# A change to a kernel

A Trainium2 kernel in Tile for eight cores. Each change is traced through the code before it is run; then its result is given, and at the end why.

## The inputs

From the reference program:

~~~python
kernel_name = 'mk_conv_preact_d1_conv_nchw8_9882b9'
_drawn_inputs = setup_float32
def setup_float32(seed: int = 0):
    np.random.seed(seed)
    _w = jnp.asarray
    def _rec_inputs():
        import jax
        import jax.numpy as jnp
        _gk = jax.random.key(0)
        x = -0.000125 + 0.9999 * jax.random.normal(jax.random.fold_in(_gk, 1), (32, 8, 256, 512), jnp.float32)
        return x
    x = _rec_inputs()
    def _L0_conv_setup():
        import jax, jax.numpy as jnp
        import numpy as np
        T, B, N, D = (32, 8, 256, 512)
        TAU = 2.0
        VTH = 1.0
        ALPHA = 4.0
        def _spike(v):
            s = jax.nn.sigmoid(ALPHA * v)
            return s + jax.lax.stop_gradient((v > 0).astype(v.dtype) - s)
        key = jax.random.key(0)
        k0, k1, k2 = jax.random.split(key, 3)
        scale = 1.0 / np.sqrt(D)
        return {'x': jax.random.normal(k0, (T, B, N, D), jnp.float32), 'tr_mx': jnp.zeros((B, N, D), jnp.float32), 'W_lif': jax.random.normal(k1, (D, D), jnp.float32) * scale, 'b_lif': jnp.zeros((D,), jnp.float32), 'W_rec': jax.random.normal(k2, (D, D), jnp.float32) * scale, 'b_rec': jnp.zeros((D,), jnp.float32)}
    _L0_conv_all = _L0_conv_setup()
    _L0_conv_in = {k: v for k, v in _L0_conv_all.items() if k in ('tr_mx', 'W_lif', 'b_lif', 'W_rec', 'b_rec', )}
    del _L0_conv_all
    return {
        "x": x,
        "L0_conv_tr_mx": _L0_conv_in["tr_mx"],
        "L0_conv_W_lif": _L0_conv_in["W_lif"],
        "L0_conv_b_lif": _L0_conv_in["b_lif"],
        "L0_conv_W_rec": _L0_conv_in["W_rec"],
        "L0_conv_b_rec": _L0_conv_in["b_rec"],
    }
def setup_float32(seed=0):
    import zlib
    import numpy as np
    out = dict(_drawn_inputs(seed))
    spreads = {'L0_conv_tr_mx': (0.0, 0.587), 'L0_conv_b_lif': (0.0, 0.1), 'L0_conv_b_rec': (0.0, 0.1)}
    factors = {}
    for name, (base, spread) in spreads.items():
        noise = np.random.default_rng([zlib.crc32(name.encode()), seed]).standard_normal(out[name].shape)
        drawn = base * np.exp(spread * noise) if base else spread * noise
        out[name] = jnp.asarray(drawn.astype(out[name].dtype))
    for name, factor in factors.items():
        out[name] = (out[name] * factor).astype(out[name].dtype)
    return out
def setup_inputs():
    return {k: jnp.asarray(v).astype(jnp.bfloat16) for k, v in setup_float32(0).items()}
~~~

## The kernel

This version passes the check below.

~~~python
import ml_dtypes
import numpy as np
from concourse import bass, mybir
from concourse.libnrt import (
    PhysicalAddress,
    get_dma_mask_from_physical,
    logical_to_physical_core_id,
)
A = mybir.AluOpType
AF = mybir.ActivationFunctionType
ET = mybir.EngineType
BF = mybir.dt.bfloat16
F32 = mybir.dt.float32
T, B, N, D = 32, 8, 256, 512
NARM = 256
RING = 5
EARLY = 12
CHUNK = 4
BATCHES = [1, 1, 1, 1, 2, 2, 2, 2, 4, 8, 8]
LOCAL = 4
SUMMED = 6
def input_shard_spec():
    return {
        "x": (None, ("core_a", "core_b"), None, None),
        "L0_conv_tr_mx": (("core_a", "core_b", "hbm"), None, None),
    }
def _consts():
    c = np.zeros((128, 40), np.float32)
    c[:, 0:32] = 2.0 ** np.arange(32)[None, :]
    c[:, 32] = 1.0
    c[65, 33] = -1.0
    return c
def _constb():
    c = np.zeros((128, 384), np.float32)
    c[:, 0:128] = np.eye(128)
    c[:, [128 + 64, 128 + 65, 128 + 96]] = -1.0
    c[:, [256 + 0, 256 + 32]] = 1.0
    return c.astype(ml_dtypes.bfloat16)
def _sel():
    s = np.zeros((8, 8, 128), np.float32)
    for r in range(8):
        s[r, 2 * (r // 2) : 2 * (r // 2) + 2, :] = 1.0 / (2 * N * D)
    return s.reshape(64, 128)
def kernel(tc, ins, outs):
    nc = tc.nc
    x, out = ins["x"], outs[0]
    consts = nc.inline_tensor(_consts(), name="gn_consts")
    constb = nc.inline_tensor(_constb(), name="gn_constb")
    seld = nc.inline_tensor(_sel(), name="gn_sel")
    pid = nc.sync.partition_id()
    own = pid % 2
    batch_of, starts = {}, []
    t0 = 0
    for j, n in enumerate(BATCHES):
        starts.append(t0)
        for t in range(t0, t0 + n):
            batch_of[t] = j
        t0 += n
    with (
        tc.tile_pool(name="const", bufs=1) as cp,
        tc.tile_pool(name="work", bufs=2) as wp,
        tc.tile_pool(name="pst", bufs=1, space=bass.MemoryType.PSUM) as pst,
        tc.tile_pool(name="ps1", bufs=2, space=bass.MemoryType.PSUM) as ps1,
        tc.tile_pool(name="ps2", bufs=2, space=bass.MemoryType.PSUM) as ps2,
        tc.tile_pool(name="pss", bufs=1, space=bass.MemoryType.PSUM) as pss,
    ):
        ring = [cp.tile([128, 8, 2 * D], BF, name=f"ring{i}") for i in range(RING)]
        recvs = {j: cp.tile([8, 2 * n], F32, name=f"recv{j}") for j, n in enumerate(BATCHES) if starts[j] >= LOCAL}
        xs, xo = {}, {}
        cst = cp.tile([128, 40], F32, name="cst")
        onesn = cp.tile([128, 128], F32, name="onesn")
        half = cp.tile([128, 32], F32, name="half")
        cbf = cp.tile([128, 384], BF, name="cbf")
        sel = cp.tile([8, 128], F32, name="sel")
        wl = cp.tile([128, 4, D], BF, name="wl")
        wr = cp.tile([128, 4, D], BF, name="wr")
        bl = cp.tile([1, D], BF, name="bl")
        br = cp.tile([128, 2, D], BF, name="br")
        lst = cp.tile([128, D], BF, name="lst")
        warm = cp.tile([128, 512], BF, name="warm")
        ident = cbf[:, 0:128]
        for t in range(T):
            xs[t] = cp.tile([128, 2 * D], BF, name=f"x{t}")
        chunks = [list(range(t, min(T, t + CHUNK))) for t in range(EARLY, T, CHUNK)]
        def load_x(t):
            src = x[t, bass.ds(own, 1)].rearrange("o (p q) d -> p (o q d)", q=2)
            nc.sync.dma_start(out=xs[t][:], in_=src)
        def load_other(t):
            src = x[t, bass.ds(1 - own, 1)].rearrange("o (p q) d -> p (o q d)", q=2)
            xo[t] = wp.tile([128, 2 * D], BF, name=f"xo{t}", tag="xo", bufs=4)
            nc.sync.dma_start(out=xo[t][:], in_=src)
        with (
            tc.collective(
                replica_groups=[list(range(8))],
                shared_outs=[r[:] for r in ring] + [r[:] for r in recvs.values()] + [xs[t][:] for t in range(EARLY, T)],
                sems=len(BATCHES) + 2 * RING + 1 + len(chunks),
            ) as cc,
            tc.manual_schedule(),
        ):
            st_sems = cc.sems[: len(BATCHES)]
            arr_sems = cc.sems[len(BATCHES) : len(BATCHES) + RING]
            credits = cc.sems[len(BATCHES) + RING : len(BATCHES) + 2 * RING]
            told = cc.sems[len(BATCHES) + 2 * RING]
            fed = cc.sems[len(BATCHES) + 2 * RING + 1 :]
            parts = {}
            negm, rstd, rs2, R = {}, {}, {}, {}
            def part(j, o=""):
                if (j, o) not in parts:
                    parts[j, o] = cp.tile([128, 2 * BATCHES[j]], F32, name=f"part{o}{j}")
                return parts[j, o]
            def add_up(t, src, o="", on_dve=False):
                j = batch_of[t]
                i = t - starts[j]
                p = part(j, o)[:, i : i + 1]
                if on_dve:
                    jd = wp.tile([128, 2 * D], BF, name="jd", bufs=1)
                    nc.vector.tensor_scalar(jd[:], src[:], 1.0, 0.0, op0=A.mult, op1=A.add, accum_out=p)
                else:
                    ja = wp.tile([128, 2 * D], BF, name="ja", bufs=1)
                    nc.scalar.activation(ja[:], src[:], AF.Identity, accum_out=p)
            def square_up(t, src, o=""):
                j = batch_of[t]
                n, i = BATCHES[j], t - starts[j]
                ja = wp.tile([128, 2 * D], BF, name="ja", bufs=1)
                nc.scalar.activation(ja[:], src[:], AF.Square, accum_out=part(j, o)[:, n + i : n + i + 1])
            def stats_send(j):
                n = BATCHES[j]
                loc = pss.tile([1, 2 * n], F32, name="loc", tag="st")
                nc.tensor.matmul(loc[:], cst[:, 32:33], part(j)[:], start=True, stop=True)
                mine = cp.tile([1, 2 * n], F32, name=f"mine{j}")
                nc.scalar.copy(mine[:], loc[:])
                inc = cc.remote_dma_broadcast_einops(
                    recvs[j][:], mine[:], remote_sem=st_sems[j], repeat="R p f -> S (R p) f"
                )
                cc.wait_inc(st_sems[j], inc, acquire=[recvs[j][:]])
            def stats_finish(j):
                n, s0 = BATCHES[j], starts[j]
                tot = pss.tile([128, 2 * n], F32, name="tot", tag="st")
                if s0 < LOCAL:
                    nc.tensor.matmul(tot[:], onesn[:], part(j)[:], start=True, stop=False)
                    nc.tensor.matmul(tot[:], onesn[:], part(j, "o")[:], start=False, stop=True)
                else:
                    nc.tensor.matmul(tot[:], sel[:], recvs[j][:], start=True, stop=True)
                ms = cp.tile([128, 2 * n], F32, name=f"ms{j}")
                m, e2 = ms[:, 0:n], ms[:, n : 2 * n]
                nm = cp.tile([128, n], F32, name=f"nm{j}")
                ve = cp.tile([128, n], F32, name=f"ve{j}")
                rd = cp.tile([128, n], F32, name=f"rd{j}")
                r2 = cp.tile([128, n], F32, name=f"r2{j}")
                sd = cp.tile([128, n], F32, name=f"sd{j}")
                rr = cp.tile([128, n], BF, name=f"rr{j}")
                for i in range(n):
                    t = s0 + i
                    negm[t] = nm[:, i : i + 1]
                    rstd[t] = rd[:, i : i + 1]
                    rs2[t] = r2[:, i : i + 1]
                    R[t] = rr[:, i : i + 1]
                nc.vector.tensor_copy(ms[:], tot[:])
                yield
                nc.vector.scalar_tensor_tensor(ve[:], m, -1.0, m, op0=A.mult, op1=A.mult)
                nc.vector.tensor_scalar(nm[:], m, -1.0, None, op0=A.mult)
                yield
                nc.vector.tensor_tensor(ve[:], ve[:], e2, op=A.add)
                nc.vector.tensor_copy(rr[64:128, :], ms[64:128, 0:n])
                yield
                nc.vector.tensor_scalar(ve[:], ve[:], 0.0, 1e-5, op0=A.max, op1=A.add)
                nc.vector.tensor_tensor(rr[96:128, :], ms[96:128, 0:n], rr[96:128, :], op=A.subtract)
                nc.gpsimd.tensor_tensor(rd[:], ve[:], half[:, 0:n], op=A.pow)
                yield
                nc.vector.tensor_tensor(sd[:], ve[:], rd[:], op=A.mult)
                nc.vector.tensor_tensor(r2[:], rd[:], cst[:, s0 : s0 + n], op=A.mult)
                yield
                nc.vector.tensor_copy(rr[0:64, :], sd[0:64, :])
                yield
                nc.vector.tensor_tensor(rr[32:64, :], sd[32:64, :], rr[32:64, :], op=A.subtract)
            pending = []
            def small(k=1):
                for _ in range(k):
                    while pending:
                        try:
                            next(pending[0])
                            break
                        except StopIteration:
                            pending.pop(0)
            xT, xm, p1, g = {}, {}, {}, {}
            state = {}
            def transposed(src):
                pt = pst.tile([128, 4, 256], BF, name="pt")
                for k in range(4):
                    for q in range(2):
                        nc.tensor.transpose(
                            pt[:, k, q * 128 : (q + 1) * 128], src[:, q * D + k * 128 : q * D + (k + 1) * 128], ident
                        )
                return pt
            def first(t):
                pt = transposed(xs[t])
                xT[t] = wp.tile([128, 4, 256], BF, name="xT", bufs=5)
                if t == 0:
                    nc.vector.tensor_scalar(
                        xT[t][:], pt[:], 1.0, 0.0, op0=A.mult, op1=A.add, accum_out=part(0)[:, 0:1]
                    )
                elif t < SUMMED:
                    i = t - starts[batch_of[t]]
                    nc.scalar.activation(
                        xT[t][:], pt[:], AF.Identity, accum_out=part(batch_of[t])[:, i : i + 1]
                    )
                else:
                    nc.scalar.activation(xT[t][:], pt[:], AF.Copy)
            def center(t):
                xm[t] = wp.tile([128, 4, 256], BF, name="xm")
                nc.scalar.activation(xm[t][:], xT[t][:], AF.Identity, bias=negm[t])
            def shifted(t):
                nc.gpsimd.tensor_tensor(xs[t][:], xs[t][:], br[:].rearrange("p q d -> p (q d)"), op=A.add)
            def product_raw(t, part=range(4)):
                if t not in p1:
                    p1[t] = ps1.tile([128, 4, 256], F32, name="p1")
                for e in part:
                    for k in range(4):
                        nc.tensor.matmul(
                            p1[t][:, e, :],
                            wl[:, k, e * 128 : (e + 1) * 128],
                            xT[t][:, k, :],
                            start=(k == 0 and e % 2 == 0),
                            stop=False,
                        )
            def product_bias(t):
                for e in range(4):
                    nc.tensor.matmul(
                        p1[t][:, e, :],
                        lst[:, e * 128 : (e + 1) * 128],
                        R[t].broadcast_to([128, 256]),
                        start=False,
                        stop=(e % 2 == 1),
                    )
            def charge(t):
                Y = wp.tile([128, 4, 256], F32, name="Y", bufs=1)
                nc.vector.scalar_tensor_tensor(Y[:], p1[t][:], rs2[t], state["u"][:], op0=A.mult, op1=A.add)
                state["Y"] = Y
            def gate(t):
                g[t] = wp.tile([128, 4, 256], BF, name="g")
                nc.vector.scalar_tensor_tensor(
                    g[t][:], state["Y"][:], float(2.0 ** (t + 1)), xm[t][:], op0=A.is_le, op1=A.mult
                )
            def reset(t):
                u = wp.tile([128, 4, 256], F32, name="u")
                nc.vector.scalar_tensor_tensor(
                    u[:], state["Y"][:], float(2.0 ** (t + 1)), state["Y"][:], op0=A.is_le, op1=A.mult
                )
                state["u"] = u
            p2s = {}
            def second(t):
                for q in range(2):
                    p2 = ps2.tile([128, D], F32, name="p2")
                    for k in range(4):
                        nc.tensor.matmul(
                            p2[:], g[t][:, k, q * 128 : (q + 1) * 128], wr[:, k, :], start=(k == 0), stop=(k == 3)
                        )
                    p2s[t, q] = p2
            def final(t, q):
                nc.vector.scalar_tensor_tensor(
                    ring[t % RING][:, 0, q * D : (q + 1) * D],
                    p2s.pop((t, q))[:],
                    rstd[t],
                    xs[t][:, q * D : (q + 1) * D],
                    op0=A.mult,
                    op1=A.add,
                )
            def phys(lg, r, par):
                return PhysicalAddress.from_phys(logical_to_physical_core_id(lg - lg % 8 + r, par, trn_type="TRN2"))
            def engines_for(me, peers):
                masks = {i: get_dma_mask_from_physical(me.phys, peers[i].phys) for i in range(1, 8)}
                engs = {}
                for i in sorted(masks, key=lambda i: bin(masks[i]).count("1")):
                    engs[i] = next(e for e in range(16) if masks[i] >> e & 1 and e not in engs.values())
                return engs
            feeds = {2 * c + 2: c for c in range(len(chunks))}
            def ship(t):
                s, nxt = t % RING, (t + 1) % RING
                slot = ring[s]
                for arm in tc.SwitchCoreId([ET.Pool], n=NARM):
                    lg, par = arm.logical, arm.node_id_4 & 1
                    r = lg % 8
                    peers = [phys(lg, i, par) for i in range(8)]
                    c = feeds.get(t)
                    if c is not None and r == 1:
                        mask = get_dma_mask_from_physical(arm.pa.phys, peers[0].phys)
                        for i in chunks[c]:
                            cc.remote_dma(
                                xs[i][:],
                                xo[i][:],
                                remote_sem=fed[c],
                                pid=peers[0].pnc,
                                routing_id=peers[0].rid,
                                dma_engine_mask=mask,
                            )
                    if c is not None and r == 0:
                        mask = get_dma_mask_from_physical(peers[1].phys, arm.pa.phys)
                        cc.wait_inc(
                            fed[c], len(chunks[c]) * bin(mask).count("1"), acquire=[xs[i][:] for i in chunks[c]]
                        )
                    if r != 0:
                        mask = get_dma_mask_from_physical(arm.pa.phys, peers[0].phys)
                        if t >= RING:
                            cc.wait_inc(credits[s], 1, block_collective=True)
                        cc.remote_dma(
                            slot[:, r, :],
                            slot[:, 0, :],
                            remote_sem=arr_sems[s],
                            pid=peers[0].pnc,
                            routing_id=peers[0].rid,
                            dma_engine_mask=mask,
                        )
                    else:
                        if t == 0:
                            cc.wait_entry_barrier(synchronizes=[slot[:]])
                        if RING <= t + 1 < T:
                            engs = engines_for(arm.pa, peers)
                            cc.remote_sem_update(
                                credits[nxt],
                                pid=peers[1].pnc,
                                routing_id=peers[1].rid,
                                dma_engine_mask=1 << engs[1],
                                release=[ring[nxt][:]],
                                local_sem=told,
                            )
                            cc.remote_dma_fused(
                                [
                                    bass.RemoteDMATransfer(
                                        dma_engine_mask=1 << engs[i],
                                        srcs=[],
                                        dsts=[
                                            bass.Dst(None, rid=peers[i].rid, pnc=peers[i].pnc, write_sem=credits[nxt].sem)
                                        ],
                                        alu_op=bass.HOSTGEN_ALU_COPY,
                                    )
                                    for i in range(2, 8)
                                ],
                                local_sem=told,
                            )
                        if t == T - 1:
                            cc.wait_inc(told, 7 * (T - RING), block_collective=True)
                        tot = sum(bin(get_dma_mask_from_physical(p.phys, peers[0].phys)).count("1") for p in peers[1:])
                        cc.wait_inc(arr_sems[s], tot, acquire=[slot[:]])
            def store(t):
                with tc.If(pid == 0):
                    nc.sync.dma_start(out=out[t].rearrange("b (p q) d -> p b (q d)", q=2), in_=ring[t % RING][:])
            nc.vector.memset(warm[:], 0.0)
            nc.vector.memset(onesn[:], 1.0 / (2 * N * D))
            nc.vector.memset(half[:], -0.5)
            wact = cp.tile([128, 8], F32, name="wact")
            nc.vector.memset(wact[:], 0.0)
            mem = cp.tile([128, 2 * D], BF, name="mem")
            nc.scalar.dma_start(out=cbf[:], in_=constb[:, :])
            nc.scalar.dma_start(out=wl[:], in_=ins["L0_conv_W_lif"][:, :].rearrange("(k p) e -> p k e", p=128))
            nc.scalar.dma_start(out=bl[:], in_=ins["L0_conv_b_lif"][:].rearrange("(o d) -> o d", o=1))
            nc.scalar.activation(wact[:], wact[:], AF.Square)
            load_x(0)
            load_other(0)
            nc.gpsimd.dma_start(out=cst[:], in_=consts[:, :])
            nc.sync.dma_start(out=mem[:], in_=ins["L0_conv_tr_mx"][0].rearrange("(p q) d -> p (q d)", q=2))
            load_x(1)
            load_other(1)
            load_x(2)
            load_other(2)
            nc.sync.dma_start(out=wr[:], in_=ins["L0_conv_W_rec"][:, :].rearrange("(k p) e -> p k e", p=128))
            nc.sync.dma_start(
                out=br[:],
                in_=ins["L0_conv_b_rec"][:].rearrange("(o q d) -> o q d", o=1, q=1).broadcast_to([128, 2, D]),
            )
            nc.sync.dma_start(out=sel[:], in_=seld[bass.ds(pid * 8, 8), :])
            load_x(3)
            load_other(3)
            for t in range(4, EARLY):
                load_x(t)
            wps = ps2.tile([128, D], F32, name="p2")
            for i in range(9):
                nc.tensor.matmul(wps[:], warm[:, 0:128], warm[:], start=True, stop=True)
            rows = ps2.tile([128, D], F32, name="p2")
            for k in range(4):
                nc.tensor.matmul(rows[:], cbf[:, 128:256], wl[:, k, :], start=(k == 0), stop=False)
            nc.tensor.matmul(rows[:], cbf[0:1, 256:384], bl[:], start=False, stop=True)
            first(0)
            square_up(0, xs[0])
            add_up(0, xo[0], "o", True)
            square_up(0, xo[0], "o")
            product_raw(0, range(2))
            memt = transposed(mem)
            u0 = wp.tile([128, 4, 256], F32, name="u")
            nc.vector.tensor_copy(u0[:], memt[:])
            state["u"] = u0
            fin = stats_finish(0)
            for _ in range(4):
                next(fin)
            product_raw(0, range(2, 4))
            rowh = wp.tile([128, D], BF, name="rowh", bufs=1)
            nc.scalar.copy(rowh[:], rows[:])
            nc.vector.scalar_tensor_tensor(lst[:], rowh[:], cst[:, 33:34], rows[:], op0=A.mult, op1=A.add)
            for _ in fin:
                pass
            center(0)
            shifted(0)
            first(1)
            product_bias(0)
            square_up(1, xs[1])
            square_up(1, xo[1], "o")
            add_up(1, xo[1], "o", True)
            done = LOCAL
            to_send = []
            def ahead(k):
                nonlocal done
                for _ in range(k):
                    if done < T:
                        if done < SUMMED:
                            first(done)
                        else:
                            add_up(done, xs[done])
                        square_up(done, xs[done])
                        done += 1
                        if done == T or batch_of[done] != batch_of[done - 1]:
                            to_send.append(batch_of[done - 1])
            def send_ready():
                while to_send:
                    stats_send(to_send.pop(0))
            def paced(t):
                if t % 2 == 0 or t // 2 >= len(chunks):
                    return
                c = chunks[t // 2]
                nc.sync.keepalive_nop([nc.sync.lower_ap(xm[t][:])])
                with tc.If(pid != 0):
                    for i in c:
                        load_x(i)
                for i in c:
                    xo[i] = wp.tile([128, 2 * D], BF, name=f"xo{i}", tag="xo", bufs=4)
                with tc.If(pid == 1):
                    for i in c:
                        nc.sync.dma_start(out=xo[i][:], in_=x[i, 0].rearrange("(p q) d -> p (q d)", q=2))
            def ship_out(t):
                ship(t)
                store(t)
            for t in range(T):
                late = t < LOCAL
                paced(t)
                charge(t)
                if late:
                    product_raw(t + 1)
                    if t + 2 >= SUMMED or t + 2 < LOCAL:
                        first(t + 2)
                    if t + 2 < LOCAL:
                        square_up(t + 2, xs[t + 2])
                        square_up(t + 2, xo[t + 2], "o")
                    send_ready()
                    gate(t)
                    reset(t)
                    if starts[batch_of[t + 1]] == t + 1:
                        pending.append(stats_finish(batch_of[t + 1]))
                        small()
                    second(t)
                    small(3)
                    final(t, 0)
                    if t + 2 < LOCAL:
                        add_up(t + 2, xo[t + 2], "o", True)
                    small(9)
                    product_bias(t + 1)
                    final(t, 1)
                    center(t + 1)
                    ship_out(t)
                    shifted(t + 1)
                    ahead(1 if t < 2 else 2)
                    continue
                if t + 2 < T:
                    j = batch_of[t + 2]
                    if starts[j] == t + 2:
                        pending.append(stats_finish(j))
                        small()
                    if t + 2 >= SUMMED:
                        first(t + 2)
                if t > LOCAL:
                    final(t - 1, 1)
                    ship_out(t - 1)
                small()
                gate(t)
                small()
                if t + 1 < T:
                    center(t + 1)
                    shifted(t + 1)
                    product_raw(t + 1)
                    product_bias(t + 1)
                second(t)
                send_ready()
                reset(t)
                small()
                final(t, 0)
                small(9)
                ahead(2 if t % 2 or t in (4, 8) else 1)
            final(T - 1, 1)
            ship_out(T - 1)
~~~

## The check

Each version is built for the chip and then run in the instruction-level simulator with its race detector on. The run must end, and the outputs must be finite and agree with the reference within bounds. A version can fail by a data race, a semaphore race, a deadlock, NaN or inf, wrong values, a read of memory that it has not written, or a refusal by the build. The simulator fills memory that was never written with NaN and refuses most reads of bytes that still belong to an earlier tile. Tile gives a tile its slot at its first write; tiles of one tag take their slots in the order in which the code first writes them, while other ready work may be reordered; a deadlock over slots is found when the kernel is built.

## Change 1, to the kernel above

~~~diff
--- before.py
+++ after.py
@@ -16,9 +16,10 @@
 RING = 5
 EARLY = 12
 CHUNK = 4
-BATCHES = [1, 1, 1, 1, 2, 2, 2, 2, 4, 8, 8]
-LOCAL = 4
-SUMMED = 6
+BATCHES = [1, 1, 1, 1] + [2] * 14
+LOCAL = 3
+LEAD = 5
+XT = 19
 def input_shard_spec():
     return {
         "x": (None, ("core_a", "core_b"), None, None),
@@ -79,8 +80,12 @@
         lst = cp.tile([128, D], BF, name="lst")
         warm = cp.tile([128, 512], BF, name="warm")
         ident = cbf[:, 0:128]
+        mem = cp.tile([128, 2 * D], BF, name="mem", tag="xx", bufs=XT)
         for t in range(T):
-            xs[t] = cp.tile([128, 2 * D], BF, name=f"x{t}")
+            if t < EARLY:
+                xs[t] = cp.tile([128, 2 * D], BF, name=f"x{t}", tag="xx", bufs=XT)
+            else:
+                xs[t] = cp.tile([128, 2 * D], BF, name=f"x{t}")
         chunks = [list(range(t, min(T, t + CHUNK))) for t in range(EARLY, T, CHUNK)]
         def load_x(t):
             src = x[t, bass.ds(own, 1)].rearrange("o (p q) d -> p (o q d)", q=2)
@@ -93,15 +98,17 @@
             tc.collective(
                 replica_groups=[list(range(8))],
                 shared_outs=[r[:] for r in ring] + [r[:] for r in recvs.values()] + [xs[t][:] for t in range(EARLY, T)],
-                sems=len(BATCHES) + 2 * RING + 1 + len(chunks),
+                sems=len(recvs) + 2 * RING + 2 + len(chunks),
             ) as cc,
             tc.manual_schedule(),
         ):
-            st_sems = cc.sems[: len(BATCHES)]
-            arr_sems = cc.sems[len(BATCHES) : len(BATCHES) + RING]
-            credits = cc.sems[len(BATCHES) + RING : len(BATCHES) + 2 * RING]
-            told = cc.sems[len(BATCHES) + 2 * RING]
-            fed = cc.sems[len(BATCHES) + 2 * RING + 1 :]
+            sems = list(cc.sems)
+            st_sems = {j: sems.pop() for j in recvs}
+            arr_sems = [sems.pop() for _ in range(RING)]
+            credits = [sems.pop() for _ in range(RING)]
+            fed = [sems.pop() for _ in chunks]
+            told = sems.pop()
+            arr_half = sems.pop()
             parts = {}
             negm, rstd, rs2, R = {}, {}, {}, {}
             def part(j, o=""):
@@ -165,13 +172,19 @@
                 yield
                 nc.vector.tensor_scalar(ve[:], ve[:], 0.0, 1e-5, op0=A.max, op1=A.add)
                 nc.vector.tensor_tensor(rr[96:128, :], ms[96:128, 0:n], rr[96:128, :], op=A.subtract)
-                nc.gpsimd.tensor_tensor(rd[:], ve[:], half[:, 0:n], op=A.pow)
-                yield
-                nc.vector.tensor_tensor(sd[:], ve[:], rd[:], op=A.mult)
-                nc.vector.tensor_tensor(r2[:], rd[:], cst[:, s0 : s0 + n], op=A.mult)
-                yield
-                nc.vector.tensor_copy(rr[0:64, :], sd[0:64, :])
-                yield
+                if n == 1:
+                    nc.gpsimd.tensor_tensor(rd[:], ve[:], half[:, 0:n], op=A.pow)
+                    yield
+                    nc.vector.tensor_tensor(rr[0:64, :], ve[0:64, :], rd[0:64, :], op=A.mult)
+                    nc.vector.tensor_tensor(sd[:], ve[:], rd[:], op=A.mult)
+                    nc.vector.tensor_tensor(r2[:], rd[:], cst[:, s0 : s0 + n], op=A.mult)
+                else:
+                    nc.scalar.activation(sd[:], ve[:], AF.Sqrt)
+                    yield
+                    nc.vector.tensor_copy(rr[0:64, :], sd[0:64, :])
+                    nc.vector.reciprocal(rd[:], sd[:])
+                    yield
+                    nc.vector.tensor_tensor(r2[:], rd[:], cst[:, s0 : s0 + n], op=A.mult)
                 nc.vector.tensor_tensor(rr[32:64, :], sd[32:64, :], rr[32:64, :], op=A.subtract)
             pending = []
             def small(k=1):
@@ -194,18 +207,13 @@
                 return pt
             def first(t):
                 pt = transposed(xs[t])
-                xT[t] = wp.tile([128, 4, 256], BF, name="xT", bufs=5)
+                xT[t] = cp.tile([128, 4, 256], BF, name=f"xT{t}", tag="xx", bufs=XT)
+                i = t - starts[batch_of[t]]
+                total = part(batch_of[t])[:, i : i + 1]
                 if t == 0:
-                    nc.vector.tensor_scalar(
-                        xT[t][:], pt[:], 1.0, 0.0, op0=A.mult, op1=A.add, accum_out=part(0)[:, 0:1]
-                    )
-                elif t < SUMMED:
-                    i = t - starts[batch_of[t]]
-                    nc.scalar.activation(
-                        xT[t][:], pt[:], AF.Identity, accum_out=part(batch_of[t])[:, i : i + 1]
-                    )
+                    nc.vector.tensor_scalar(xT[t][:], pt[:], 1.0, 0.0, op0=A.mult, op1=A.add, accum_out=total)
                 else:
-                    nc.scalar.activation(xT[t][:], pt[:], AF.Copy)
+                    nc.scalar.activation(xT[t][:], pt[:], AF.Identity, accum_out=total)
             def center(t):
                 xm[t] = wp.tile([128, 4, 256], BF, name="xm")
                 nc.scalar.activation(xm[t][:], xT[t][:], AF.Identity, bias=negm[t])
@@ -242,7 +250,7 @@
                     g[t][:], state["Y"][:], float(2.0 ** (t + 1)), xm[t][:], op0=A.is_le, op1=A.mult
                 )
             def reset(t):
-                u = wp.tile([128, 4, 256], F32, name="u")
+                u = wp.tile([128, 4, 256], F32, name="u", bufs=1)
                 nc.vector.scalar_tensor_tensor(
                     u[:], state["Y"][:], float(2.0 ** (t + 1)), state["Y"][:], op0=A.is_le, op1=A.mult
                 )
@@ -274,9 +282,10 @@
                     engs[i] = next(e for e in range(16) if masks[i] >> e & 1 and e not in engs.values())
                 return engs
             feeds = {2 * c + 2: c for c in range(len(chunks))}
-            def ship(t):
+            def ship(t, half=None):
                 s, nxt = t % RING, (t + 1) % RING
-                slot = ring[s]
+                slot = ring[s][:] if half is None else ring[s][:, :, half * D : (half + 1) * D]
+                arrived = arr_half if half == 0 else arr_sems[s]
                 for arm in tc.SwitchCoreId([ET.Pool], n=NARM):
                     lg, par = arm.logical, arm.node_id_4 & 1
                     r = lg % 8
@@ -305,14 +314,14 @@
                         cc.remote_dma(
                             slot[:, r, :],
                             slot[:, 0, :],
-                            remote_sem=arr_sems[s],
+                            remote_sem=arrived,
                             pid=peers[0].pnc,
                             routing_id=peers[0].rid,
                             dma_engine_mask=mask,
                         )
                     else:
-                        if t == 0:
-                            cc.wait_entry_barrier(synchronizes=[slot[:]])
+                        if half == 0:
+                            cc.wait_entry_barrier(synchronizes=[ring[s][:]])
                         if RING <= t + 1 < T:
                             engs = engines_for(arm.pa, peers)
                             cc.remote_sem_update(
@@ -340,20 +349,23 @@
                         if t == T - 1:
                             cc.wait_inc(told, 7 * (T - RING), block_collective=True)
                         tot = sum(bin(get_dma_mask_from_physical(p.phys, peers[0].phys)).count("1") for p in peers[1:])
-                        cc.wait_inc(arr_sems[s], tot, acquire=[slot[:]])
-            def store(t):
+                        cc.wait_inc(arrived, tot, acquire=[slot])
+            def store(t, half=None):
+                dst = out[t].rearrange("b (p q) d -> p b (q d)", q=2)
+                src = ring[t % RING][:]
+                if half is not None:
+                    dst, src = (v[:, :, half * D : (half + 1) * D] for v in (dst, src))
                 with tc.If(pid == 0):
-                    nc.sync.dma_start(out=out[t].rearrange("b (p q) d -> p b (q d)", q=2), in_=ring[t % RING][:])
+                    nc.sync.dma_start(out=dst, in_=src)
             nc.vector.memset(warm[:], 0.0)
             nc.vector.memset(onesn[:], 1.0 / (2 * N * D))
             nc.vector.memset(half[:], -0.5)
             wact = cp.tile([128, 8], F32, name="wact")
             nc.vector.memset(wact[:], 0.0)
-            mem = cp.tile([128, 2 * D], BF, name="mem")
             nc.scalar.dma_start(out=cbf[:], in_=constb[:, :])
             nc.scalar.dma_start(out=wl[:], in_=ins["L0_conv_W_lif"][:, :].rearrange("(k p) e -> p k e", p=128))
             nc.scalar.dma_start(out=bl[:], in_=ins["L0_conv_b_lif"][:].rearrange("(o d) -> o d", o=1))
-            nc.scalar.activation(wact[:], wact[:], AF.Square)
+            nc.scalar.activation(wact[:], wact[:], AF.Sqrt)
             load_x(0)
             load_other(0)
             nc.gpsimd.dma_start(out=cst[:], in_=consts[:, :])
@@ -368,32 +380,31 @@
                 in_=ins["L0_conv_b_rec"][:].rearrange("(o q d) -> o q d", o=1, q=1).broadcast_to([128, 2, D]),
             )
             nc.sync.dma_start(out=sel[:], in_=seld[bass.ds(pid * 8, 8), :])
-            load_x(3)
-            load_other(3)
-            for t in range(4, EARLY):
+            for t in range(3, EARLY):
                 load_x(t)
             wps = ps2.tile([128, D], F32, name="p2")
             for i in range(9):
                 nc.tensor.matmul(wps[:], warm[:, 0:128], warm[:], start=True, stop=True)
+            first(0)
+            square_up(0, xs[0])
+            add_up(0, xo[0], "o", True)
+            square_up(0, xo[0], "o")
             rows = ps2.tile([128, D], F32, name="p2")
             for k in range(4):
                 nc.tensor.matmul(rows[:], cbf[:, 128:256], wl[:, k, :], start=(k == 0), stop=False)
             nc.tensor.matmul(rows[:], cbf[0:1, 256:384], bl[:], start=False, stop=True)
-            first(0)
-            square_up(0, xs[0])
-            add_up(0, xo[0], "o", True)
-            square_up(0, xo[0], "o")
+            rowh = wp.tile([128, D], BF, name="rowh", tag="jd", bufs=1)
+            nc.scalar.copy(rowh[:], rows[:])
+            square_up(1, xs[1])
             product_raw(0, range(2))
-            memt = transposed(mem)
-            u0 = wp.tile([128, 4, 256], F32, name="u")
-            nc.vector.tensor_copy(u0[:], memt[:])
-            state["u"] = u0
             fin = stats_finish(0)
             for _ in range(4):
                 next(fin)
+            memt = transposed(mem)
+            u0 = wp.tile([128, 4, 256], F32, name="u", bufs=1)
+            nc.scalar.activation(u0[:], memt[:], AF.Copy)
+            state["u"] = u0
             product_raw(0, range(2, 4))
-            rowh = wp.tile([128, D], BF, name="rowh", bufs=1)
-            nc.scalar.copy(rowh[:], rows[:])
             nc.vector.scalar_tensor_tensor(lst[:], rowh[:], cst[:, 33:34], rows[:], op0=A.mult, op1=A.add)
             for _ in fin:
                 pass
@@ -401,26 +412,8 @@
             shifted(0)
             first(1)
             product_bias(0)
-            square_up(1, xs[1])
             square_up(1, xo[1], "o")
             add_up(1, xo[1], "o", True)
-            done = LOCAL
-            to_send = []
-            def ahead(k):
-                nonlocal done
-                for _ in range(k):
-                    if done < T:
-                        if done < SUMMED:
-                            first(done)
-                        else:
-                            add_up(done, xs[done])
-                        square_up(done, xs[done])
-                        done += 1
-                        if done == T or batch_of[done] != batch_of[done - 1]:
-                            to_send.append(batch_of[done - 1])
-            def send_ready():
-                while to_send:
-                    stats_send(to_send.pop(0))
             def paced(t):
                 if t % 2 == 0 or t // 2 >= len(chunks):
                     return
@@ -434,63 +427,58 @@
                 with tc.If(pid == 1):
                     for i in c:
                         nc.sync.dma_start(out=xo[i][:], in_=x[i, 0].rearrange("(p q) d -> p (q d)", q=2))
-            def ship_out(t):
-                ship(t)
-                store(t)
+            def ship_out(t, half=None):
+                ship(t, half)
+                store(t, half)
+            order = {0: [2, 3], 1: [4, 5], 2: [6, 7]}
             for t in range(T):
-                late = t < LOCAL
                 paced(t)
+                late = t < LEAD - 1
                 charge(t)
+                if t + 1 < T:
+                    product_raw(t + 1)
+                if not late:
+                    if t > LEAD - 1:
+                        final(t - 1, 1)
+                        ship_out(t - 1)
+                    if t + 1 < T:
+                        product_bias(t + 1)
+                for i in order.get(t, [t + LEAD]):
+                    if i < T:
+                        first(i)
+                        square_up(i, xs[i])
+                        if i < LOCAL:
+                            square_up(i, xo[i], "o")
+                for i in order.get(t - 1, [t - 1 + LEAD]) if t > 0 else []:
+                    if i < T and i >= LOCAL and (i == T - 1 or batch_of[i + 1] != batch_of[i]):
+                        stats_send(batch_of[i])
+                gate(t)
+                small()
+                if not late and t + 1 < T:
+                    center(t + 1)
+                    shifted(t + 1)
+                reset(t)
+                if late and starts[batch_of[t + 1]] == t + 1:
+                    pending.append(stats_finish(batch_of[t + 1]))
+                    small()
+                second(t)
+                if late and t + 2 < LOCAL:
+                    add_up(t + 2, xo[t + 2], "o", True)
+                small()
+                final(t, 0)
                 if late:
-                    product_raw(t + 1)
-                    if t + 2 >= SUMMED or t + 2 < LOCAL:
-                        first(t + 2)
-                    if t + 2 < LOCAL:
-                        square_up(t + 2, xs[t + 2])
-                        square_up(t + 2, xo[t + 2], "o")
-                    send_ready()
-                    gate(t)
-                    reset(t)
-                    if starts[batch_of[t + 1]] == t + 1:
-                        pending.append(stats_finish(batch_of[t + 1]))
-                        small()
-                    second(t)
-                    small(3)
-                    final(t, 0)
-                    if t + 2 < LOCAL:
-                        add_up(t + 2, xo[t + 2], "o", True)
+                    if t == 0:
+                        ship_out(t, 0)
+                    small(2)
+                    final(t, 1)
                     small(9)
                     product_bias(t + 1)
-                    final(t, 1)
                     center(t + 1)
-                    ship_out(t)
+                    ship_out(t, 1 if t == 0 else None)
                     shifted(t + 1)
-                    ahead(1 if t < 2 else 2)
-                    continue
-                if t + 2 < T:
-                    j = batch_of[t + 2]
-                    if starts[j] == t + 2:
-                        pending.append(stats_finish(j))
-                        small()
-                    if t + 2 >= SUMMED:
-                        first(t + 2)
-                if t > LOCAL:
-                    final(t - 1, 1)
-                    ship_out(t - 1)
-                small()
-                gate(t)
-                small()
-                if t + 1 < T:
-                    center(t + 1)
-                    shifted(t + 1)
-                    product_raw(t + 1)
-                    product_bias(t + 1)
-                second(t)
-                send_ready()
-                reset(t)
-                small()
-                final(t, 0)
                 small(9)
-                ahead(2 if t % 2 or t in (4, 8) else 1)
+                if t + 2 < T and starts[batch_of[t + 2]] == t + 2 and t + 2 > LEAD:
+                    pending.append(stats_finish(batch_of[t + 2]))
+                    small()
             final(T - 1, 1)
             ship_out(T - 1)
~~~

### Trace

1. The diff, hunk by hunk.
 - Constants: BATCHES becomes four 1s and fourteen 2s; LOCAL is 3; LEAD = 5 and XT = 19 are new; SUMMED goes.
 - Tag "xx" in pool `cp` takes `mem`, x0..x11 and every xT; x12..x31 keep their own tiles.
 - Semaphores are popped from a list; `arr_half` is new.
 - `stats_finish`: pairs use Sqrt and reciprocal; yields move.
 - `first` always sums; `u` gets one buffer.
 - `ship`/`store` take a half; step 0 ships in two halves.
 - Prologue: `rowh` moves to tag "jd", `u0` is written by the scalar engine, and the order changes.
 - Main loop: rewritten, with no `ahead`; `product_bias` and the `stats_finish` calls move.

2. Batches. 4 + 28 = 32 = T. Starts are 0, 1, 2, 3, 4, 6, 8, ..., 30, so batch 4 holds t = 4, 5 and batch 5 holds 6, 7. `recvs` covers j = 3..17, which is 15 tiles. Pops are 15 + 5 + 5 + 5 + 1 + 1 = 32, and `sems` asks for 15 + 10 + 2 + 5 = 32. They match.

3. Space in SBUF, in bytes. The ring takes 81920, "xx" 19 × 2048 = 38912, x12..x31 40960, the constants with `wact` 15424. The `wp` pool takes xo 8192, ja 2048, jd 2048, xm 4096, g 4096, Y 4096 and u 4096, which is 28672. Small tiles at 32 bytes: 18 × 7 statistics, 21 parts, 15 mine, 15 recv, which is 177 × 32 = 5664. The total is 211552, against about 212608 for the same sum over the passing code, and a limit of about 208 KiB. It fits. PSUM stays at 1 + 4 + 2 + 1 banks.

4. Can the "xx" slots deadlock? First writes run x0, mem, x1..x11, then xT0..xT5: 13 + 6 = 19 slots. xT6, written at t=2, needs an old tile gone; x0 was last read by `final(0, 1)` at t=0. Even if taken in strict rotation, xT10 at t=5 would need x3 (done at t=3), and xT11 at t=6 would need x4, whose `final(4, 1)` is in t=5. The last, xT18 at t=13, would need x11, done at t=12. In that rotation the first reuse of an xT slot, by xT19 at t=14, would replace xT0, long finished. No cycle.

5. `u` with one buffer: `charge(t)` reads the old u before `reset(t)` writes the new one from Y. `rowh` in tag "jd": the first jd is only written, by `add_up(0, ...)`; `rowh` follows, is read for `lst`, and the next jd is `add_up(1, ...)` after it. Both orders hold.

6. Is xT ready for `product_raw(t + 1)`? first(1) is in the prologue; order[0] gives 2, 3; order[1] gives 4, 5; order[2] gives 6, 7; t=3 gives 8. Each precedes its use. For core 0 the fed chunk 12..15 is acquired by ship(2), and first(12) is at t=7.

7. Half ships. With half 0 the wait is on `arr_half`, with half 1 on `arr_sems[0]`, and each gets `tot` from seven senders once before slot 0 is reused at t=5. `if half == 0:` still makes core 0 wait for the entry barrier over the whole ring[0]. Nothing open.

8. New operands. Sqrt on the scalar engine and `nc.vector.reciprocal` are the route the Trainium skill's ScalarE page names in place of Rsqrt. `u0` written by ACT from PSUM `memt` is a read, which that engine is allowed. `ve` is at least 1e-5, so the root is finite.

9. Statistics timing, early steps. At t=3, `starts[batch_of[4]] == 4` appends stats_finish(4); `small()`, `small()`, `small(2)` and `small(9)` run it to its end before `product_bias(4)`. At t=4 `product_bias(5)` reads R[5], a column of the same finished rr4. Good.

10. Next batch. At the end of t=4, after `small(9)`, the test `starts[batch_of[t + 2]] == t + 2 and t + 2 > LEAD` holds with t+2 = 6. stats_finish(5) is appended, and a single `small()` follows. One `next` emits the `tot` matmul, makes the tiles, fills negm, rstd, rs2 and R, emits `nc.vector.tensor_copy(ms[:], tot[:])`, and stops at the first yield. No write to rr5 has been emitted: the first, `tensor_copy(rr[64:128, :], ms[64:128, 0:n])`, is two steps later.

11. What does t=5 emit before another `small()`? The order is `paced(5)`, `charge(5)`, `product_raw(6)`, `final(4, 1)`, `ship_out(4)`, then `product_bias(6)`. That last uses `R[t].broadcast_to([128, 256])` with R[6] = rr5[:, 0:1] as the moving operand. The next `small()` comes only after `gate(5)`. Does any other line write rr5 first? The tile name `rr{j}` is used only in stats_finish(5), and nothing clears it. Thus four matmuls read all 128 partitions of a tile whose every write stands later in the code. Data dependencies follow that order, so no wait can pair the read with a later write; the write would be ordered after the read instead.

12. Does the block intend otherwise? `center(6)` comes after one more `small()`, which emits nm, so the mean is in time; r2 for `charge(6)` is emitted by the rest of t=5. Only rr is late. The passing code had `small()` calls, then `product_bias(t + 1)` late in the step; the new code hoisted `product_bias` above them. The same happens at t = 7, 9, ..., 29, for each pair that starts at t+1.

13. Weighing. Steps 2 to 9 leave no fault. Step 11 is certain on every schedule and first met at t=5. The read is of bytes that rr5 never received: never-written memory, or another tile's. Such memory is NaN in the simulator, so NaN in p1[6] would be a second form of the same fault, and a refusal of the unwritten tile at build time a third; a read of unwritten memory is the direct one. Forecast: the check fails on the unwritten rr5.

Verdict before the run: it reads memory that it has not written, or goes out of bounds (chance of passing: 3 in 100).

### Result

The version read memory that it had not written, or went out of bounds.

~~~text
concourse.bass_interp.WorkerFailure: Worker process crashed during simulation: 2 (exit code 1), 5 (exit code 1), 8 (exit code 1)
Worker 2 raised RuntimeError: Attempt to read data for sbuf tensor rr5_2281 (id: 185) accessed memory that's uninitialized
(The other workers' errors are in this exception's `raised`, and on stderr.)
~~~

## Trying a fix

Steps 10 and 11 found it: rr5_2281 in worker 2's message is `rr5`, read by `product_bias(6)` in step 5. A repair must emit every write of `rr` first; `small(9)` at the append does so for every later pair and leaves the hoisted `product_bias` in place.

~~~diff
--- before.py
+++ after.py
@@ -480,5 +480,5 @@
                 if t + 2 < T and starts[batch_of[t + 2]] == t + 2 and t + 2 > LEAD:
                     pending.append(stats_finish(batch_of[t + 2]))
-                    small()
+                    small(9)
             final(T - 1, 1)
             ship_out(T - 1)
~~~

For n = 2 `stats_finish` has five yields, so six calls of `next` finish it, and `small(9)` allows nine. All of rr5 is then written before `product_bias(6)`, and likewise for the pairs up to 30. No tile, semaphore or space is added. Batch 5 is sent at t=3 and finished at the end of t=4, so no wait on a later send arises. The remaining risk is a fault hidden behind the early crash, in the half ships or the slots of "xx". Chance of passing: 87 in 100.

The patched version passed the check.

The run confirms that finishing each later pair at its append suffices; the patched version was not run on a chip. The patch cures the fault and keeps the hoisted `product_bias`. It gives up spreading the statistics steps over the next step: all of them now stand before `charge(t + 1)`. Moving `product_bias(t + 1)` below that step's `small(9)` would also mend the order, at the price of the hoist.

## Why change 1 failed

The rule comes from the code and the message: reads and writes are tied in the order in which the code makes them, so a later write cannot feed an earlier read. Before the change, from t=4 on, the append stood early in the step, and that step's `small(9)` drained it. A chip would be harmed: the matmuls would add a bias from whatever bytes lay there (not run).

The trace in hindsight. Steps 10 and 11 decided it and reached the real cause. The recounts hold: 32 semaphores, 211552 bytes, 19 slots of "xx", first meeting at t=5, repeats at t = 7 to 29.

One false step. Step 8 calls Sqrt and reciprocal "the route" that the Trainium skill's ScalarE page names; that page gives reciprocal followed by a Sqrt, and the code does Sqrt first.

Step 12 leaves out that the earlier kernel's `small(9)` had already drained the batch in the preceding step. The patched version keeps the hoist that step 12 names and passes, so the hoist alone does not break the order: it breaks because only one `next` stands between the late append and the hoisted read.

Step 13 left a build refusal open; the message shows that the build passed. Its NaN alternative did not occur either. No second fault was named, and the patched run showed none.

To carry over. When work emitted through a generator is moved, or its consumer is hoisted, count the `next` calls between the append and the first read of each tile, and check that every write that the read needs falls within the count.
